# A change to a kernel

A Trainium2 kernel in raw Bass. Each change is traced through the code before it is run; then its result is given, and at the end why.

## The inputs

The reference program's inputs, by name, type and shape:

~~~text
x: float32 [4096, 128]
adj: float32 [4096, 4096]
L0_gnn_x2: float32 [4096, 128]
L0_gnn_eps1: float32 [1]
L0_gnn_eps2: float32 [1]
L0_gnn_W1: float32 [3, 128, 128]
L0_gnn_b1: float32 [3, 128]
L0_gnn_W2: float32 [3, 128, 128]
L0_gnn_b2: float32 [3, 128]
L0_gnn_Wm: float32 [128, 256]
L0_gnn_bm: float32 [128]
L1_gnn_W: float32 [128, 128]
L1_gnn_b: float32 [128]
~~~

## The kernel

This version passes the check below. Parts that the changes do not touch are left out, as marked.

~~~python
from contextlib import ExitStack
import concourse.bass as bass
from concourse import mybir
F32 = mybir.dt.float32
F32R = mybir.dt.float32r
ALU = mybir.AluOpType
ACT = mybir.ActivationFunctionType
AX = mybir.AxisListType
P = 128
# ... lines 10 to 18 stand in the diff
    G = 16
    CH = N // (32 * G)
    TB = 4
    UN = CH // 2
    UC = N // UN // 4
    QS = range(CH)
    PAIRS = CH // 2
    TILES = CH * CH
    assert D == P and UC == 256
    A_v = adj.rearrange("(u g h i) (v a k) -> u h v a i g k", u=UN, g=G, h=2, i=32, v=UN, a=4)
    x_stage = [t.rearrange("(v a t j) d -> v a j t d", v=UN, a=4, t=8, j=32) for t in (x, x2)]
    y_v = y_dram.rearrange("(u a b h j) d -> u h a j b d", u=UN, a=4, b=TB, h=2, j=32)
    out_v = out.rearrange("(u a b h j) d -> u h a j b d", u=UN, a=4, b=TB, h=2, j=32)
    with ExitStack() as ctx:
        def sb(name, shape, dt=F32, c=ctx):
            return c.enter_context(nc.sbuf_tensor(name, shape, dt))
        def sem(name):
            return ctx.enter_context(nc.semaphore(name))
        Sh = sb("S_hi", [P, CH, TB, D], F32R)
        Sl = sb("S_lo", [P, CH, TB, D], F32R)
# ... lines 39 to 45 stand in the diff
        bT = sb("bias_T", [P, 2 * LAYERS])
        ax_scale = sb("ax_scale", [P, 2])
        deg_part = sb("deg_part", [P, UN, G])
        deg_quad = sb("deg_quad", [P, G])
        deg = sb("deg", [P, TB])
        deg_zero = sb("deg_zero", [P, TB])
        deg_pow = sb("deg_pow", [P, TB])
        dinv = sb("dinv", [P, TB])
        dinv_all = sb("dinv_all", [P, CH, TB])
# ... lines 55 to 60 left out
        R = sb("A_rows", [P, 2, G, UC])
        T = sb("A_cols", [P, 4, TB, G, 32])
        H = sb("A_hi", [P, 2, TB, G * 32], F32R)
        L = sb("A_lo", [P, 2, TB, G * 32], F32R)
        with ExitStack() as first:
            Xh1 = sb("x_hi", [P, CH, TB, D], F32R, first)
            Xl1 = sb("x_lo", [P, CH, TB, D], F32R, first)
            Xh2 = sb("x2_hi", [P, CH, TB, D], F32R, first)
            Xl2 = sb("x2_lo", [P, CH, TB, D], F32R, first)
# ... lines 70 to 87 stand in the diff
        masks = sem("masks")
        scale_ready = sem("scale_ready")
# ... lines 90 to 96 stand in the diff
        deg_cols, deg_summed = sem("deg_cols"), sem("deg_summed")
        merged = sem("merged")
        norm_step, pow_done, y_done = sem("norm_step"), sem("pow_done"), sem("y_done")
        yt_done, yt_ready, support = sem("yt_done"), sem("yt_ready"), sem("support")
        s_step, sh_done, sl_done, yp_done = sem("s_step"), sem("sh_done"), sem("sl_done"), sem("yp_done")
        y_stored, plain_ready = sem("y_stored"), sem("plain_ready")
        prod_ready, prod_t = sem("prod_ready"), sem("prod_t")
# ... lines 104 to 110 stand in the diff
        stage = [x_stage_buf, [t3[:, 0], t3[:, 1]], x_stage_buf, x_stage_buf]
# ... lines 112 to 155 stand in the diff
                sp.dma_start(w_stage[:, 6:8, :], Wm.rearrange("e (s d) -> e s d", s=2)).then_inc(weights_in, 16)
# ... lines 157 to 168 stand in the diff
            load_x(3)
            sp.wait_ge(deg_half, 4)
            load_rows(1, 0, 0, 3)
            sp.wait_ge(xl_done, 8)
            load_weights()
            def chunk_rows(c, u, h):
                for v in range(UN):
                    sp.wait_ge(deg_half, 8 * c + 2 * v - 2)
                    load_rows(v % 2, u, h, v)
# ... lines 178 to 181 left out
            def pair_rows(r):
                for n, (par, q) in enumerate(UNITS):
                    if isinstance(r, int) and n < 2:
                        sp.wait_ge(deg_half, TILES - 2 + 2 * n)
                    elif isinstance(r, int) and n < 4:
                        sp.wait_ge(l_used, TILES)
                    else:
                        sp.wait_ge(t_done, TILES + 16 * r + 2 * (n - 4) + 2)
                    load_rows(n % 4, r, par, q // 2)
            pair_rows(0)
            with sp.Fori(1, PAIRS) as r:
# ... lines 193 to 203 stand in the diff
                                        base=32 * s, pattern=[[-1, P]], channel_multiplier=1).then_inc(masks, 1)
                pool.wait_ge(masks, 8 + s)
            def low(dst, t, hi):
                return nc.gpsimd.tensor_tensor(dst.rearrange("p t n -> p (t n)"),
# ... lines 208 to 214 stand in the diff
                start = isinstance(c, int) and c == 0
                for q in QS:
                    n = CH * c + q
# ... lines 218 to 224 stand in the diff
            with pool.Fori(1, CH) as c:
                chunk_low(c)
            def powers2(k):
                pool.wait_ge(norm2_step, NORM2 * k + NORM2)
# ... lines 229 to 245 stand in the diff
                pair_low(r)
            powers2(CH - 2)
            powers2(CH - 1)
        @block.scalar
        def _(act):
            nc_act = nc.scalar
            act.dma_start(bm_row[:], bm.rearrange("(o d) -> o d", o=1).to_broadcast([P, D])).then_inc(consts_in, 16)
# ... lines 253 to 261 stand in the diff
                return nc_act.activation(dst.rearrange("p t n -> p (t n)"), t.rearrange("p t g i -> p (t g i)"), ACT.Copy)
            def take_ax(pc, t):
                if t == 0:
                    act.wait_ge(acc1_done, pc + 1)
                    if not (isinstance(pc, int) and pc == 0):
                        act.wait_ge(merged, pc)
                    else:
                        act.wait_ge(scale_ready, 1)
                        act.wait_ge(wt_done, 1)
                else:
                    act.wait_ge(l_used, CH * pc + CH)
                nc_act.activation(hid[:, t], acc[t][:], ACT.Copy, scale=ax_scale[:, t:t + 1]).then_inc(hid_ready, 1)
            def relu(pc, layer):
                for t in range(2):
                    act.wait_ge(hid_done, 2 * LAYERS * pc + 2 * layer + t + 1)
                    dst, src = hid[:, t], hidp[t][:]
                    if layer == LAYERS - 1:
                        dst = dst.rearrange("p (b a i) -> p a b i", a=4, b=TB)
                        src = src.rearrange("p (a b i) -> p a b i", a=4, b=TB)
                    i = LAYERS * t + layer
                    nc_act.activation(dst, src, ACT.Relu, bias=bT[:, i:i + 1]).then_inc(hid_ready, 1)
            def take_yt(pc, dst):
                act.wait_ge(yt_done, pc + 1)
                if not (isinstance(pc, int) and pc == 0):
                    act.wait_ge(support, pc)
                nc_act.activation(dst, U[:], ACT.Copy).then_inc(yt_ready, 1)
            def s_high(pc):
                act.wait_ge(s_step, SSTEP * pc + 2)
                nc_act.activation(Sh[:, pc], V[:].rearrange("p (b d) -> p b d", b=TB), ACT.Copy).then_inc(sh_done, 1)
            def store_y(pc, u, h, src):
                act.wait_ge(yp_done, pc + 1)
                for a in range(4):
                    act.dma_start(y_v[u, h, a], src[32 * a:32 * a + 32]).then_inc(y_stored, 16)
            def chunk_high(c, u=None, h=None):
                first = isinstance(c, int) and c == 0
                second = isinstance(c, int) and c == 1
# ... lines 298 to 310 stand in the diff
                            nc_act.activation(WT[:, 4:8].rearrange("p s d -> p (s d)"), hidp[1][:], ACT.Copy).then_inc(wt_ready, 1)
                            nc_act.activation(WT[:, 8], V[:, 0:P], ACT.Copy).then_inc(wt_ready, 1)
                            nc_act.activation(bT[:], V[:, P:P + 2 * LAYERS], ACT.Copy).then_inc(wt_ready, 1)
                            act.wait_ge(wt_ready, 4)
                        continue
                    pc = c - 1
                    if q == 0:
# ... lines 318 to 328 stand in the diff
                        store_y(pc - 1, u, h, S32[:, 0])
                    if q == 7:
                        take_yt(pc, S32[:, 1].rearrange("p b d -> p (b d)"))
            chunk_high(0)
            chunk_high(1)
            with act.Fori(1, UN) as u:
                for h in range(2):
# ... lines 336 to 355 stand in the diff
                act.wait_ge(out_ready, 2 * r + par + 1)
                for a in range(4):
# ... lines 358 to 375 stand in the diff
                            store_y(CH - 2, UN - 1, 0, S32[:, 0])
                        if p == 3:
# ... lines 378 to 396 stand in the diff
                            load_y(r, par)
                take_prod(r, 0)
            pair_high(0)
            with act.Fori(1, PAIRS) as r:
                pair_high(r)
            take_prod(PAIRS - 1, 1)
            store_out(PAIRS - 1, 0)
            store_out(PAIRS - 1, 1)
            for par in range(2):
                act.wait_ge(stored[par], 64 * PAIRS)
        @block.vector
# ... lines 408 to 420 stand in the diff
                                            ALU.subtract).then_inc(xl_done, 1)
            def steps(signal, base):
                count = [0]
                def step(ins):
                    count[0] += 1
                    ins.then_inc(signal, 1)
                    dve.wait_ge(signal, base + count[0])
                return step
            def moments_of(z, step):
                for i in range(TB):
                    last = nc.vector.bn_stats(stats[:, i], z[:, i])
# ... lines 432 to 440 left out
            def norm1(pc, z):
                step = steps(norm_step, NORM * pc)
                dve.wait_ge(deg_summed, pc + 1)
                for a in range(4):
                    last = nc.vector.tensor_scalar(deg[32 * a:32 * a + 32], U[32 * a:32 * a + 32, 4 * a:4 * a + 4],
                                                   1.0, None, ALU.add)
                step(last)
                step(nc.vector.tensor_scalar(deg_zero[:], deg[:], 0.0, None, ALU.is_equal))
                step(nc.vector.tensor_tensor(deg[:], deg[:], deg_zero[:], ALU.add))
                dve.wait_ge(merged, pc + 1)
                if not (isinstance(pc, int) and pc == 0):
# ... lines 452 to 459 stand in the diff
                nc.vector.tensor_tensor(dinv[:], deg_pow[:], deg_zero[:], ALU.subtract).then_inc(norm_step, 1)
                for i in range(TB):
                    last = nc.vector.tensor_scalar(z[:, i], z[:, i], mean[:, i:i + 1], rstd[:, i:i + 1],
                                                   ALU.subtract, ALU.mult)
# ... lines 464 to 477 stand in the diff
                for i in range(TB):
                    last = nc.vector.scalar_tensor_tensor(z[:, i], v4[:, i], dinv[:, i:i + 1], z[:, i], ALU.mult, ALU.add)
                last.then_inc(yp_done, 1)
            def chunk_cols(c):
                first = isinstance(c, int) and c == 0
                second = isinstance(c, int) and c == 1
# ... lines 484 to 508 stand in the diff
                                                ALU.add).then_inc(deg_cols, 1)
            dve.wait_ge(consts_in, 64)
            nc.vector.tensor_scalar(ax_scale[:], ax_scale[:], 1.0, 1.0, ALU.add, ALU.add).then_inc(scale_ready, 1)
            chunk_cols(0)
            chunk_cols(1)
            with dve.Fori(2, CH) as c:
# ... lines 515 to 521 stand in the diff
                u4 = U[:].rearrange("p (b d) -> p b d", b=TB)
                step = steps(norm2_step, NORM2 * k)
                dve.wait_ge(prod_t, k + 1)
                dve.wait_ge(y_back[par], 64 * (r + 1))
                for i in range(TB):
                    last = nc.vector.scalar_tensor_tensor(z[:, i], u4[:, i], dinv_all[:, k, i:i + 1], y_in[:, par, i],
                                                          ALU.mult, ALU.add)
                step(last)
                moments_of(z, step)
            def norm2_end(k, par):
                z = z_out[:, par]
                dve.wait_ge(pow2_done, k + 1)
                for i in range(TB):
                    last = nc.vector.tensor_scalar(z[:, i], z[:, i], mean[:, i:i + 1], rstd[:, i:i + 1],
                                                   ALU.subtract, ALU.mult)
                last.then_inc(out_ready, 1)
            def pair_cols(r, prev):
                start = isinstance(r, int)
                for p in range(16):
                    n = p // 2
                    if p % 2 == 0:
# ... lines 543 to 567 stand in the diff
                        if p == 6:
                            norm1(CH - 1, z_last)
# ... lines 570 to 584 stand in the diff
            with dve.Fori(1, PAIRS) as r:
                pair_cols(r, r - 1)
            for par in range(2):
                norm2(CH - 2 + par, PAIRS - 1, par)
                norm2_end(CH - 2 + par, par)
        @block.tensor
        def _(pe):
            mm = nc.tensor.matmul
            def transpose_weights():
# ... lines 594 to 602 stand in the diff
                for t in range(2):
                    pe.wait_ge(hid_ready, 2 * (LAYERS + 1) * pc + 2 * i + t + 1)
                    mm(hidp[t][:], WT[:, LAYERS * t + i], hid[:, t], start=True, stop=True).then_inc(hid_done, 1)
            def degrees(pc):
                pe.wait_ge(deg_cols, pc + 1)
                if not (isinstance(pc, int) and pc == 0):
                    pe.wait_ge(yt_ready, pc)
                mm(U[:, 0:G], quad_sum[:], deg_quad[:], start=True, stop=True).then_inc(deg_summed, 1)
            def merge(pc):
# ... lines 612 to 626 stand in the diff
                for i in range(TB):
                    last = mm(V[:, P * i:P * i + P], yt[:, P * i:P * i + P], WT[:, 8], start=True, stop=True)
                last.then_inc(support, 1)
            yt = S32[:, 1].rearrange("p b d -> p (b d)")
            def chunk_product(c):
                first = isinstance(c, int) and c == 0
                for q in QS:
                    n = CH * c + q
                    if first and q % 2 == 0:
                        pe.wait_ge(xl_done, q + 2)
                    pe.wait_ge(h_done, n + 1)
                    for t in range(2):
                        if q == 0 and not first:
                            pe.wait_ge(hid_ready, 2 * (LAYERS + 1) * (c - 1) + t + 1)
                        for kk in range(TB):
                            mm(acc[t][:], Xh[t][:, q, kk], H[:, q % 2, kk], start=q == 0 and kk == 0, stop=False)
                            last = mm(acc[t][:], Xl[t][:, q, kk], H[:, q % 2, kk], start=False, stop=False)
                    last.then_inc(h_used, 1)
# ... lines 645 to 647 left out
                    else:
                        if q < LAYERS:
                            layer(c - 1, q)
                        if q == 2:
                            degrees(c - 1)
                        if q == 3:
                            merge(c - 1)
                        if q == 6:
# ... lines 656 to 662 stand in the diff
                        if q == 7 and t == 0:
                            last.then_inc(acc1_done, 1)
                    last.then_inc(l_used, 1)
            chunk_product(0)
            chunk_product(1)
            with pe.Fori(2, CH) as c:
# ... lines 669 to 688 stand in the diff
                        else:
# ... lines 690 to 711 stand in the diff
                        if p == 2:
                            degrees(CH - 1)
                        if p == 4:
                            merge(CH - 1)
                        if p == 8:
# ... lines 717 to 736 stand in the diff
def kernel(**inputs):
    import numpy as np
    import concourse.bacc as bacc
    from concourse.bass_utils import run_bass_kernel_spmd as run
# ... lines 741 to 751 left out
~~~

## The check

Each version is built for the chip and then run in the instruction-level simulator with its race detector on. The run must end, and the outputs must be finite and agree with the reference within bounds. A version can fail by a data race, a semaphore race, a deadlock, NaN or inf, wrong values, a read of memory that it has not written, or a refusal by the build. The simulator fills memory that was never written with NaN and refuses most reads of bytes that still belong to an earlier tile.

## Change 1, to the kernel above

~~~diff
--- before.py
+++ after.py
@@ -10,9 +10,8 @@
 LN_EPS = 1e-5
 LAYERS = 3
 ORDER = [(0, q) for q in range(6)] + [(1, q) for q in range(6)] + [(0, 6), (0, 7), (1, 6), (1, 7)]
-KIND = ["P", "F", "P", "D", "P", "F", "P", "P"]
-KINDS = [KIND[q] for _, q in ORDER]
-PLAIN = [q for q in range(8) if KIND[q] == "F"]
+PLAIN = [1, 4, 7]
+SPLIT = [q not in PLAIN for _, q in ORDER]
 UNITS = [ORDER[p] for p in range(0, len(ORDER), 2)]
 def program(nc, x, adj, x2, eps1, eps2, W1, b1, W2, b2, Wm, bm, W, b, out, y_dram):
     N, D = x.shape
@@ -39,7 +38,7 @@
         S32 = sb("S_plain", [P, 2, TB, D])
         hid = sb("hidden", [P, 2, TB * P])
         WT = sb("weights_T", [P, 9, P])
-        ident = sb("ident", [P, P])
+        ident_r = sb("ident", [P, P], F32R)
         quad_sum = sb("quad_sum", [P, P])
         bm_row = sb("bm_row", [P, D])
         b_row = sb("b_row", [P, D])
@@ -70,18 +69,21 @@
         Xh, Xl = (Xh1, Xh2), (Xl1, Xl2)
         H2 = sb("A_hi_2", [P, TB, G * 32], F32R)
         y_in = sb("y_in", [P, 2, TB, D])
-        sb("keep_x_hi", [P, 2, TB, D])
+        S32_last = sb("S_plain_last", [P, TB, D])
+        sb("keep_x_hi", [P, TB, D])
         L2 = sb("A_lo_2", [P, TB, G * 32], F32R)
         z_out = sb("z_out", [P, 2, TB, D])
         sb("keep_x_lo", [P, 2, TB, D])
         R2 = sb("A_rows_2", [P, 2, G, UC])
+        ident = ident_r[:].bitcast(F32)
+        plain_S = dict(zip(PLAIN, (S32[:, 1], S32[:, 0], S32_last[:])))
         R_slot = [R[:, 0], R[:, 1], R2[:, 0], R2[:, 1]]
         H_slot = [H[:, 0], H[:, 1], H2[:]]
         L_slot = [L[:, 0], L[:, 1], L2[:]]
         bank = [ctx.enter_context(nc.psum_tensor(f"bank{i}", [P, 512], F32)) for i in range(6)]
         acc, hidp, V, U = bank[0:2], bank[2:4], bank[4], bank[5]
         rows_in = [sem(f"rows_in{i}") for i in range(4)]
-        x_in = [sem(f"x_in{v}") for v in range(UN)]
+        x_in = [[sem(f"x{t + 1}_in{v}") for v in range(UN)] for t in range(2)]
         weights_in = sem("weights_in")
         consts_in = sem("consts_in")
         xh_done, xl_done = sem("xh_done"), sem("xl_done")
@@ -90,7 +92,7 @@
         wt_done, wt_ready = sem("wt_done"), sem("wt_ready")
         t_done, deg_half = sem("t_done"), sem("deg_half")
         h_done = sem("h_done")
-        pool_l, dve_l = sem("pool_l"), sem("dve_l")
+        l_done = sem("l_done")
         h_used, l_used, t_used = sem("h_used"), sem("l_used"), sem("t_used")
         acc1_done = sem("acc1_done")
         hid_ready, hid_done = sem("hid_ready"), sem("hid_done")
@@ -104,7 +106,7 @@
         y_back = [sem(f"y_back{i}") for i in range(2)]
         norm2_step, pow2_done, out_ready = sem("norm2_step"), sem("pow2_done"), sem("out_ready")
         stored = [sem(f"stored{i}") for i in range(2)]
-        NORM, SSTEP, NORM2 = 11, 2, 5
+        NORM, SSTEP, NORM2 = 9, 2, 5
         x_stage_buf = [hid[:].rearrange("p t (s d) -> p (t s) d", d=D),
                        S32[:].rearrange("p t s d -> p (t s) d")]
         t3 = T[:, 3].rearrange("p t g i -> p (t g i)").rearrange("p (t s d) -> p t s d", t=2, d=D)
@@ -112,44 +114,40 @@
         w_stage = hid[:].rearrange("p t (s d) -> p (t s) d", d=D)
         w_last = S32[:, 0, 0, :]
         biases = S32[0:2 * LAYERS, 0, 1, :]
-        def before(p, kinds):
-            return sum(KINDS[i] in kinds for i in range(p))
-        NSPLIT, NPOOL, NDVE, NPLAIN = (before(16, k) for k in ("PD", "P", "D", "F"))
+        def before(p, split=True):
+            return sum(x == split for x in SPLIT[:p])
+        NSPLIT, NPLAIN = before(16), before(16, False)
+        SLOT_OF = [0, 1, 2, 0, 1, 2, 0, 1, 2, 1]
+        assert len(SLOT_OF) == NSPLIT
+        def slot_at(p):
+            return SLOT_OF[before(p)]
         def split_no(r, p):
-            return NSPLIT * r + before(p, "PD")
-        def low_made(eng, r, p):
-            if KINDS[p] == "P":
-                eng.wait_ge(pool_l, TILES + NPOOL * r + before(p, "P") + 1)
-            else:
-                eng.wait_ge(dve_l, NDVE * r + before(p, "D") + 1)
+            return NSPLIT * r + before(p)
         def slot_free(eng, r, p, used):
-            s = before(p, "PD")
-            if isinstance(r, int) and r == 0 and s < 3:
-                if s < 2:
-                    eng.wait_ge(used, TILES - 1 + s)
+            s = before(p)
+            back = next(d for d in range(1, NSPLIT) if SLOT_OF[s - d] == SLOT_OF[s])
+            if isinstance(r, int) and r == 0 and back > s:
+                if SLOT_OF[s] < 2:
+                    eng.wait_ge(used, TILES - 1 + SLOT_OF[s])
                 else:
                     eng.wait_ge(l_used, TILES)
             else:
-                eng.wait_ge(used, TILES + split_no(r, p) - 2)
-        def low_was_made(eng, r, p):
-            split = [i for i in range(16) if KINDS[i] != "F"]
-            s = before(p, "PD")
-            if s >= 3:
-                low_made(eng, r, split[s - 3])
-            elif not isinstance(r, int):
-                low_made(eng, r - 1, split[s - 3])
-            elif s < 2:
-                eng.wait_ge(pool_l, TILES - 1 + s)
+                eng.wait_ge(used, TILES + split_no(r, p) - back + 1)
+        def tile_used(eng, r, p):
+            if SPLIT[p]:
+                eng.wait_ge(l_used, TILES + split_no(r, p) + 1)
+            else:
+                eng.wait_ge(t_used, NPLAIN * r + before(p, False) + 1)
         block = ctx.enter_context(nc.Block())
         @block.sync
         def _(sp):
             def load_rows(slot, u, h, v):
                 for a in range(4):
                     sp.dma_start(R_slot[slot][32 * a:32 * a + 32], A_v[u, h, v, a]).then_inc(rows_in[slot], 16)
-            def load_x(v):
-                for t in range(2):
+            def load_x(v, ts=(0, 1)):
+                for t in ts:
                     for a in range(4):
-                        sp.dma_start(stage[v][t][32 * a:32 * a + 32], x_stage[t][v, a]).then_inc(x_in[v], 16)
+                        sp.dma_start(stage[v][t][32 * a:32 * a + 32], x_stage[t][v, a]).then_inc(x_in[t][v], 16)
             def load_weights():
                 for t, w in enumerate((W1, W2)):
                     sp.dma_start(w_stage[:, 3 * t:3 * t + 3, :], w.rearrange("l e d -> e l d")).then_inc(weights_in, 16)
@@ -157,12 +155,13 @@
                 sp.dma_start(w_last, W).then_inc(weights_in, 16)
                 for t, bias in enumerate((b1, b2)):
                     sp.dma_start(biases[LAYERS * t:LAYERS * t + LAYERS], bias).then_inc(weights_in, 16)
-            load_x(0)
+            load_x(0, [0])
             load_rows(0, 0, 0, 0)
+            load_x(0, [1])
             load_x(1)
+            load_rows(1, 0, 0, 1)
             sp.wait_ge(xl_done, 2)
             load_x(2)
-            load_rows(1, 0, 0, 1)
             sp.wait_ge(deg_half, 2)
             load_rows(0, 0, 0, 2)
             sp.wait_ge(xl_done, 6)
@@ -193,11 +192,11 @@
                 pair_rows(r)
         @block.gpsimd
         def _(pool):
-            nc.gpsimd.memset(ident[:], 0.0).then_inc(masks, 1)
+            nc.gpsimd.memset(ident, 0.0).then_inc(masks, 1)
             nc.gpsimd.memset(quad_sum[:], 0.0).then_inc(masks, 1)
             nc.gpsimd.memset(minus_half[:], -0.5).then_inc(masks, 1)
             pool.wait_ge(masks, 2)
-            nc.gpsimd.affine_select(out=ident[:], in_=ident[:], compare_op=ALU.not_equal, fill=1.0, base=0,
+            nc.gpsimd.affine_select(out=ident_r[:], in_=ident, compare_op=ALU.not_equal, fill=1.0, base=0,
                                     pattern=[[-1, P]], channel_multiplier=1).then_inc(masks, 1)
             for s in range(-3, 4):
                 nc.gpsimd.affine_select(out=quad_sum[:], in_=quad_sum[:], compare_op=ALU.not_equal, fill=1.0,
@@ -208,7 +207,7 @@
                                                t.rearrange("p t g i -> p (t g i)"),
                                                hi.rearrange("p t n -> p (t n)").bitcast(F32), ALU.subtract)
             def powers(pc):
-                pool.wait_ge(norm_step, NORM * pc + 10)
+                pool.wait_ge(norm_step, NORM * pc + NORM - 1)
                 nc.gpsimd.tensor_tensor(rstd[:], var_eps[:], minus_half[:], ALU.pow).then_inc(pow_done, 1)
                 nc.gpsimd.tensor_tensor(deg_pow[:], deg[:], minus_half[:], ALU.pow).then_inc(pow_done, 1)
             def chunk_low(c):
@@ -218,7 +217,7 @@
                     pool.wait_ge(h_done, n + 1)
                     if not (start and q < 2):
                         pool.wait_ge(l_used, n - 1)
-                    low(L[:, q % 2], T[:, q % 4], H[:, q % 2]).then_inc(pool_l, 1)
+                    low(L[:, q % 2], T[:, q % 4], H[:, q % 2]).then_inc(l_done, 1)
                     if q == 5 and not start:
                         powers(c - 1)
             chunk_low(0)
@@ -229,17 +228,17 @@
                 nc.gpsimd.tensor_tensor(rstd[:], var_eps[:], minus_half[:], ALU.pow).then_inc(pow2_done, 1)
             def pair_low(r):
                 start = isinstance(r, int)
-                for p, kind in enumerate(KINDS):
-                    if kind == "P":
-                        s = before(p, "PD") % 3
+                for p in range(16):
+                    if SPLIT[p]:
+                        s = slot_at(p)
                         pool.wait_ge(h_done, TILES + split_no(r, p) + 1)
                         slot_free(pool, r, p, l_used)
-                        low(L_slot[s], T[:, p % 4], H_slot[s]).then_inc(pool_l, 1)
+                        low(L_slot[s], T[:, p % 4], H_slot[s]).then_inc(l_done, 1)
                     if start and p == 6:
                         powers(CH - 1)
-                    if not start and p == 4:
+                    if not start and p == 0:
                         powers2(2 * r - 2)
-                    if not start and p == 8:
+                    if not start and p == 5:
                         powers2(2 * r - 1)
             pair_low(0)
             with pool.Fori(1, PAIRS) as r:
@@ -253,9 +252,9 @@
             act.dma_start(b_row[:], b.rearrange("(o d) -> o d", o=1).to_broadcast([P, D])).then_inc(consts_in, 16)
             for t, e in enumerate((eps1, eps2)):
                 act.dma_start(ax_scale[:, t:t + 1], e.rearrange("(o d) -> o d", o=1).to_broadcast([P, 1])).then_inc(consts_in, 16)
-            def x_high(v):
-                act.wait_ge(x_in[v], 128)
-                for t in range(2):
+            def x_high(v, ts=(0, 1)):
+                for t in ts:
+                    act.wait_ge(x_in[t][v], 64)
                     dst = Xh[t][:, 2 * v:2 * v + 2].rearrange("p h b d -> p b h d")
                     nc_act.activation(dst, stage[v][t].rearrange("p (b h) d -> p b h d", h=2), ACT.Copy).then_inc(xh_done, 1)
             def high(dst, t):
@@ -298,13 +297,15 @@
                 for q in QS:
                     n = CH * c + q
                     if first and q % 2 == 0:
-                        x_high(q // 2)
+                        x_high(q // 2, [0] if q == 0 else (0, 1))
                     act.wait_ge(t_done, n + 1)
                     if not (first and q < 2):
                         act.wait_ge(h_used, n - 1)
-                        act.wait_ge(pool_l, n - 1)
+                        act.wait_ge(l_done, n - 1)
                     high(H[:, q % 2], T[:, q % 4]).then_inc(h_done, 1)
                     if first:
+                        if q == 0:
+                            x_high(0, [1])
                         if q == 7:
                             act.wait_ge(wt_done, 1)
                             nc_act.activation(WT[:, 0:4].rearrange("p s d -> p (s d)"), hidp[0][:], ACT.Copy).then_inc(wt_ready, 1)
@@ -318,11 +319,11 @@
                         take_ax(pc, 0)
                         take_ax(pc, 1)
                     if q == 1:
+                        if not second:
+                            s_high(pc - 1)
                         relu(pc, 0)
                     if q == 2:
                         relu(pc, 1)
-                        if not second:
-                            s_high(pc - 1)
                     if q == 3:
                         relu(pc, 2)
                     if q == 4 and not second:
@@ -336,20 +337,21 @@
                     chunk_high(2 * u + h, u - 1, h)
             def take_prod(r, par):
                 k = 2 * r + par
-                act.wait_ge(l_used, TILES + split_no(r, ORDER.index((par, CH - 1))) + 1)
+                tile_used(act, r, ORDER.index((par, CH - 1)))
                 if isinstance(r, int) and r == 0:
-                    act.wait_ge(support, CH)
-                    act.wait_ge(y_stored, 64 * CH)
-                elif par == 0:
+                    if par == 0:
+                        act.wait_ge(support, CH)
+                    else:
+                        act.wait_ge(y_stored, 64 * CH)
+                else:
                     act.wait_ge(prod_t, k - 1)
-                else:
-                    act.wait_ge(prod_t, k)
                 nc_act.activation(hid[:, par].rearrange("p (b a i) -> p a b i", a=4, b=TB),
                                   acc[par][:].rearrange("p (a b i) -> p a b i", a=4, b=TB), ACT.Copy).then_inc(prod_ready, 1)
             def load_y(r, par):
                 k = 2 * r + par
                 if not (isinstance(r, int) and r == 0):
                     act.wait_ge(norm2_step, NORM2 * (k - 2) + 1)
+                act.wait_ge(y_stored, 64 * k + 64)
                 for a in range(4):
                     act.dma_start(y_in[32 * a:32 * a + 32, par], y_v[r, par, a]).then_inc(y_back[par], 16)
             def store_out(r, par):
@@ -358,18 +360,18 @@
                     act.dma_start(out_v[r, par, a], z_out[32 * a:32 * a + 32, par]).then_inc(stored[par], 16)
             def pair_high(r):
                 start = isinstance(r, int)
-                for p, kind in enumerate(KINDS):
-                    if kind != "F":
+                for p in range(16):
+                    if SPLIT[p]:
                         act.wait_ge(t_done, TILES + 16 * r + p + 1)
                         slot_free(act, r, p, h_used)
-                        low_was_made(act, r, p)
-                        high(H_slot[before(p, "PD") % 3], T[:, p % 4]).then_inc(h_done, 1)
+                        slot_free(act, r, p, l_done)
+                        high(H_slot[slot_at(p)], T[:, p % 4]).then_inc(h_done, 1)
                     if start:
                         if p == 0:
                             take_ax(CH - 1, 0)
                             take_ax(CH - 1, 1)
+                        if p == 1:
                             s_high(CH - 2)
-                        if p == 1:
                             relu(CH - 1, 0)
                         if p == 2:
                             relu(CH - 1, 1)
@@ -378,19 +380,20 @@
                             relu(CH - 1, 2)
                         if p == 9:
                             take_yt(CH - 1, hid[:, 0])
-                        if p == 10:
+                        if p == 11:
                             s_high(CH - 1)
+                        if p == 14:
                             store_y(CH - 1, UN - 1, 1, hid[:, 1].rearrange("p (b d) -> p b d", b=TB))
-                            act.wait_ge(y_stored, 64 * CH)
-                            act.wait_ge(l_used, TILES)
                     else:
-                        if p == 2:
+                        if p == 0:
                             take_prod(r - 1, 1)
-                        if p == 8:
+                        if p == 5:
                             store_out(r - 1, 0)
-                        if p == 10:
+                        if p == 9:
                             store_out(r - 1, 1)
                     if p == 13:
+                        if start:
+                            act.wait_ge(l_used, TILES)
                         for par in range(2):
                             if not start:
                                 act.wait_ge(stored[par], 64 * r)
@@ -408,13 +411,9 @@
         def _(dve):
             def transpose_tile(slot, half, src):
                 return nc.vector.transpose(T[:, slot], src.rearrange("p g (b h j) -> p h b g j", h=2, j=32)[:, half])
-            def low(dst, t, hi):
-                return nc.vector.tensor_tensor(dst.rearrange("p t n -> p (t n)"),
-                                               t.rearrange("p t g i -> p (t g i)"),
-                                               hi.rearrange("p t n -> p (t n)").bitcast(F32), ALU.subtract)
-            def x_low(v):
-                dve.wait_ge(xh_done, 2 * v + 2)
-                for t in range(2):
+            def x_low(v, ts=(0, 1)):
+                for t in ts:
+                    dve.wait_ge(xh_done, 2 * v + t + 1)
                     hi = Xh[t][:, 2 * v:2 * v + 2].rearrange("p h b d -> p b h d").bitcast(F32)
                     lo = Xl[t][:, 2 * v:2 * v + 2].rearrange("p h b d -> p b h d")
                     nc.vector.tensor_tensor(lo, stage[v][t].rearrange("p (b h) d -> p b h d", h=2), hi,
@@ -452,8 +451,6 @@
                     dve.wait_ge(y_stored, 64 * pc)
                 step(nc.vector.tensor_tensor(z, V[:].rearrange("p (b d) -> p b d", b=TB),
                                              bm_row[:].unsqueeze(1).to_broadcast([P, TB, D]), ALU.add))
-                step(nc.vector.tensor_tensor(z, z, Xh1[:, pc].bitcast(F32), ALU.add))
-                step(nc.vector.tensor_tensor(z, z, Xl1[:, pc].bitcast(F32), ALU.add))
                 moments_of(z, step)
             def norm1_end(pc, z):
                 dve.wait_ge(pow_done, 2 * pc + 2)
@@ -464,14 +461,15 @@
                 last.then_inc(y_done, 1)
                 dve.wait_ge(norm_step, NORM * pc + NORM)
                 nc.vector.tensor_copy(dinv_all[:, pc], dinv[:])
-            def support_end(pc, z):
-                v4 = V[:].rearrange("p (b d) -> p b d", b=TB)
+            v4 = V[:].rearrange("p (b d) -> p b d", b=TB)
+            def support_scale(pc):
                 step = steps(s_step, SSTEP * pc)
                 dve.wait_ge(support, pc + 1)
                 step(nc.vector.tensor_tensor(v4, v4, b_row[:].unsqueeze(1).to_broadcast([P, TB, D]), ALU.add))
                 for i in range(TB):
                     last = nc.vector.tensor_scalar(v4[:, i], v4[:, i], dinv[:, i:i + 1], None, ALU.mult)
-                step(last)
+                last.then_inc(s_step, 1)
+            def support_end(pc, z):
                 dve.wait_ge(sh_done, pc + 1)
                 nc.vector.tensor_tensor(Sl[:, pc], v4, Sh[:, pc].bitcast(F32), ALU.subtract).then_inc(sl_done, 1)
                 dve.wait_ge(y_done, pc + 1)
@@ -484,25 +482,30 @@
                 for q in QS:
                     n, u = CH * c + q, q // 2
                     if first and q % 2 == 0:
-                        x_low(u)
+                        x_low(u, [0] if q == 0 else (0, 1))
                     if first and q == 2:
                         dve.wait_ge(xl_done, 4)
                     if q % 2 == 0:
                         dve.wait_ge(rows_in[u % 2], 64 * (2 * c + u // 2 + 1))
                     if not (first and q < 4):
-                        dve.wait_ge(pool_l, n - 3)
+                        dve.wait_ge(l_done, n - 3)
                     transpose_tile(q % 4, q % 2, R_slot[u % 2]).then_inc(t_done, 1)
+                    if q == 0 and first:
+                        x_low(0, [1])
                     if q == 0 and not first:
                         dve.wait_ge(deg_cols, c)
                     half = slice(8 * (q % 2), 8 * (q % 2) + 8)
                     nc.vector.tensor_reduce(deg_part[:, u, half], R_slot[u % 2][:, half], AX.X, ALU.add).then_inc(deg_half, 1)
+                    if q == 1 and not (first or second):
+                        support_scale(c - 2)
                     if q == 2 and not (first or second):
                         support_end(c - 2, S32[:, 0])
+                    if q == 5 and not first:
+                        norm1(c - 1, S32[:, 0])
                     if q == 6 and not first:
-                        norm1(c - 1, S32[:, 0])
+                        norm1_end(c - 1, S32[:, 0])
                     if q == 7:
                         if not first:
-                            norm1_end(c - 1, S32[:, 0])
                             dve.wait_ge(deg_summed, c)
                         dve.wait_ge(deg_half, CH * c + CH)
                         nc.vector.tensor_reduce(deg_quad[:], deg_part[:].rearrange("p u g -> p g u"), AX.X,
@@ -515,7 +518,7 @@
                 chunk_cols(c)
             def plain(i):
                 q = PLAIN[i]
-                nc.vector.tensor_tensor(S32[:, 1 - i], Sh[:, q].bitcast(F32), Sl[:, q].bitcast(F32),
+                nc.vector.tensor_tensor(plain_S[q], Sh[:, q].bitcast(F32), Sl[:, q].bitcast(F32),
                                         ALU.add).then_inc(plain_ready, 1)
             def norm2(k, r, par):
                 z = z_out[:, par]
@@ -543,25 +546,20 @@
                         loads = 16 if n % 4 < 2 else 0
                         dve.wait_ge(rows_in[n % 4], 64 * (loads + 2 * r + n // 4 + 1))
                     if start and p < 4:
-                        dve.wait_ge(pool_l, TILES - 3 + p)
+                        dve.wait_ge(l_done, TILES - 3 + p)
                     else:
                         rr, pp = (r, p - 4) if p >= 4 else (r - 1, p + 12)
-                        if KINDS[pp] == "F":
-                            dve.wait_ge(t_used, NPLAIN * rr + before(pp, "F") + 1)
+                        if SPLIT[pp]:
+                            dve.wait_ge(l_done, TILES + split_no(rr, pp) + 1)
                         else:
-                            low_made(dve, rr, pp)
+                            tile_used(dve, rr, pp)
                     transpose_tile(p % 4, p % 2, R_slot[n % 4]).then_inc(t_done, 1)
-                    if p > 0 and KINDS[p - 1] == "D":
-                        s = before(p - 1, "PD") % 3
-                        dve.wait_ge(h_done, TILES + split_no(r, p - 1) + 1)
-                        slot_free(dve, r, p - 1, l_used)
-                        low(L_slot[s], T[:, (p - 1) % 4], H_slot[s]).then_inc(dve_l, 1)
                     if start:
-                        if p == 0:
+                        if p == 1:
+                            support_scale(CH - 2)
+                            plain(0)
+                        if p == 2:
                             support_end(CH - 2, S32[:, 0])
-                            dve.wait_ge(support, CH - 1)
-                            dve.wait_ge(sl_done, CH - 1)
-                            plain(0)
                         if p == 3:
                             dve.wait_ge(y_stored, 64 * (CH - 1))
                             plain(1)
@@ -570,15 +568,20 @@
                         if p == 8:
                             norm1_end(CH - 1, z_last)
                         if p == 11:
+                            support_scale(CH - 1)
+                        if p == 12:
                             support_end(CH - 1, z_last)
+                            dve.wait_ge(sl_done, CH)
+                            dve.wait_ge(l_used, TILES)
+                            plain(2)
                     else:
+                        if p == 1:
+                            norm2(2 * r - 2, r - 1, 0)
                         if p == 3:
-                            norm2(2 * r - 2, r - 1, 0)
+                            norm2_end(2 * r - 2, 0)
                         if p == 5:
-                            norm2_end(2 * r - 2, 0)
+                            norm2(2 * r - 1, r - 1, 1)
                         if p == 8:
-                            norm2(2 * r - 1, r - 1, 1)
-                        if p == 10:
                             norm2_end(2 * r - 1, 1)
             z_last = hid[:, 1].rearrange("p (b d) -> p b d", b=TB)
             pair_cols(0, None)
@@ -594,9 +597,9 @@
                 pe.wait_ge(weights_in, 96)
                 pe.wait_ge(masks, 11)
                 for i in range(8):
-                    nc.tensor.transpose(hidp[i // 4][:, P * (i % 4):P * (i % 4) + P], w_stage[:, i], ident[:])
-                nc.tensor.transpose(V[:, 0:P], w_last, ident[:])
-                nc.tensor.transpose(V[:, P:P + 2 * LAYERS], biases, ident[0:2 * LAYERS, 0:2 * LAYERS]).then_inc(wt_done, 1)
+                    nc.tensor.transpose(hidp[i // 4][:, P * (i % 4):P * (i % 4) + P], w_stage[:, i], ident)
+                nc.tensor.transpose(V[:, 0:P], w_last, ident)
+                nc.tensor.transpose(V[:, P:P + 2 * LAYERS], biases, ident_r[0:2 * LAYERS, 0:2 * LAYERS].bitcast(F32)).then_inc(wt_done, 1)
             def layer(pc, i):
                 if i == 0 and isinstance(pc, int) and pc == 0:
                     pe.wait_ge(wt_ready, 4)
@@ -612,15 +615,17 @@
                 pe.wait_ge(hid_ready, 2 * (LAYERS + 1) * (pc + 1))
                 if not (isinstance(pc, int) and pc == 0):
                     pe.wait_ge(yp_done, pc)
+                mm(V[:], ident_r[:], Xh1[:, pc].rearrange("p b d -> p (b d)"), start=True, stop=False)
+                mm(V[:], ident_r[:], Xl1[:, pc].rearrange("p b d -> p (b d)"), start=False, stop=False)
                 for i in range(TB):
                     for t in range(2):
                         last = mm(V[:, P * i:P * i + P], hid[:, t, P * i:P * i + P], WT[:, 2 * LAYERS + t],
-                                  start=t == 0, stop=t == 1)
+                                  start=False, stop=(i, t) == (TB - 1, 1))
                 last.then_inc(merged, 1)
             def transpose_y(pc, z):
                 pe.wait_ge(y_done, pc + 1)
                 for i in range(TB):
-                    last = nc.tensor.transpose(U[:, P * i:P * i + P], z[:, i], ident[:])
+                    last = nc.tensor.transpose(U[:, P * i:P * i + P], z[:, i], ident)
                 last.then_inc(yt_done, 1)
             def supports(pc, yt):
                 pe.wait_ge(yt_ready, pc + 1)
@@ -656,7 +661,7 @@
                             transpose_y(c - 1, S32[:, 0])
                         if q == 7:
                             supports(c - 1, yt)
-                    pe.wait_ge(pool_l, n + 1)
+                    pe.wait_ge(l_done, n + 1)
                     for t in range(2):
                         for kk in range(TB):
                             last = mm(acc[t][:], Xh[t][:, q, kk], L[:, q % 2, kk], start=False, stop=q == 7 and kk == TB - 1)
@@ -669,20 +674,19 @@
                 chunk_product(c)
             def transpose_product(k, par):
                 pe.wait_ge(prod_ready, k + 1)
-                if par == 1:
+                if isinstance(k, int) and k == 0:
+                    pe.wait_ge(yt_ready, CH)
+                else:
                     pe.wait_ge(norm2_step, NORM2 * (k - 1) + 1)
                 for i in range(TB):
-                    last = nc.tensor.transpose(U[:, P * i:P * i + P], hid[:, par, P * i:P * i + P], ident[:])
+                    last = nc.tensor.transpose(U[:, P * i:P * i + P], hid[:, par, P * i:P * i + P], ident)
                 last.then_inc(prod_t, 1)
             def pair_product(r):
                 start = isinstance(r, int)
                 for p, (par, q) in enumerate(ORDER):
-                    if start and p == 0:
-                        pe.wait_ge(sh_done, CH - 1)
-                        pe.wait_ge(sl_done, CH - 1)
-                    if start and p == 13:
-                        pe.wait_ge(sh_done, CH)
-                        pe.wait_ge(sl_done, CH)
+                    if start and q in (0, CH - 2):
+                        pe.wait_ge(sh_done, CH - 2 if q == 0 else CH - 1)
+                        pe.wait_ge(sl_done, CH - 2 if q == 0 else CH - 1)
                     if q == 0:
                         if start:
                             pe.wait_ge(hid_ready, 2 * (LAYERS + 1) * (CH - 1) + par + 1)
@@ -690,22 +694,21 @@
                             pe.wait_ge(prod_ready, 2 * r - 1 + par)
                     first, end = q == 0, q == 7
                     a = acc[par][:]
-                    if KINDS[p] == "F":
-                        i = PLAIN.index(q)
+                    if SPLIT[p]:
+                        slot = slot_at(p)
+                        pe.wait_ge(h_done, TILES + split_no(r, p) + 1)
+                        for kk in range(TB):
+                            mm(a, Sh[:, q, kk], H_slot[slot][:, kk], start=first and kk == 0, stop=False)
+                            last = mm(a, Sl[:, q, kk], H_slot[slot][:, kk], start=False, stop=False)
+                        last.then_inc(h_used, 1)
+                    else:
                         pe.wait_ge(t_done, TILES + 16 * r + p + 1)
                         if start:
-                            pe.wait_ge(plain_ready, i + 1)
+                            pe.wait_ge(plain_ready, PLAIN.index(q) + 1)
                         for kk in range(TB):
-                            last = mm(a, S32[:, 1 - i, kk], T[:, p % 4, kk].rearrange("p g i -> p (g i)"),
-                                      start=False, stop=False)
+                            last = mm(a, plain_S[q][:, kk], T[:, p % 4, kk].rearrange("p g i -> p (g i)"),
+                                      start=False, stop=end and kk == TB - 1)
                         last.then_inc(t_used, 1)
-                    else:
-                        s = before(p, "PD") % 3
-                        pe.wait_ge(h_done, TILES + split_no(r, p) + 1)
-                        for kk in range(TB):
-                            mm(a, Sh[:, q, kk], H_slot[s][:, kk], start=first and kk == 0, stop=False)
-                            last = mm(a, Sl[:, q, kk], H_slot[s][:, kk], start=False, stop=False)
-                        last.then_inc(h_used, 1)
                     if start:
                         if p in (0, 1, 2):
                             layer(CH - 1, p)
@@ -717,20 +720,18 @@
                             transpose_y(CH - 1, hid[:, 1].rearrange("p (b d) -> p b d", b=TB))
                         if p == 9:
                             supports(CH - 1, hid[:, 0])
-                    else:
-                        if p == 0:
-                            transpose_product(2 * r - 2, 0)
-                        if p == 6:
-                            transpose_product(2 * r - 1, 1)
-                    if KINDS[p] != "F":
-                        low_made(pe, r, p)
+                    elif p == 2:
+                        transpose_product(2 * r - 1, 1)
+                    if p == 14:
+                        transpose_product(2 * r, 0)
+                    if SPLIT[p]:
+                        pe.wait_ge(l_done, TILES + split_no(r, p) + 1)
                         for kk in range(TB):
-                            last = mm(a, Sh[:, q, kk], L_slot[s][:, kk], start=False, stop=end and kk == TB - 1)
+                            last = mm(a, Sh[:, q, kk], L_slot[slot][:, kk], start=False, stop=False)
                         last.then_inc(l_used, 1)
             pair_product(0)
             with pe.Fori(1, PAIRS) as r:
                 pair_product(r)
-            transpose_product(CH - 2, 0)
             transpose_product(CH - 1, 1)
 _INS = ["x", "adj", "L0_gnn_x2", "L0_gnn_eps1", "L0_gnn_eps2", "L0_gnn_W1", "L0_gnn_b1", "L0_gnn_W2", "L0_gnn_b2",
         "L0_gnn_Wm", "L0_gnn_bm", "L1_gnn_W", "L1_gnn_b"]
~~~

### Trace

**Step 1. Hunks in order.**
- Constants: `PLAIN = [1, 4, 7]`, `SPLIT`.
- Buffers: `ident_r` as F32R; new `S32_last`; `keep_x_hi` halved; `plain_S`.
- Semaphores: `x_in[t][v]`; `l_done` replaces `pool_l`/`dve_l`; `NORM` 11 to 9.
- Helpers: `SLOT_OF`, `slot_free`, `tile_used`.
- SP: load order. Pool: `ident` through F32R, all lows, powers moved.
- ACT: `x_high` by `t`; `s_high` earlier; waits of `take_prod` and `load_y`; `pair_high` positions, with a `y_stored` wait removed.
- DVE: two adds leave `norm1`; `support_scale` split out; `plain(2)`; positions.
- PE: `merge` adds x through the identity; `transpose_product` moves; plain tiles may end a group.

**Step 2. Sizes and slots.**
UC == 256 gives N = 4096, CH = 8, UN = 4, PAIRS = 4, TILES = 64. Split positions are p = 0,2,3,5,6,8,9,11,12,14, so NSPLIT = 10 and NPLAIN = 6, matching the assert.

Do the `back` values wrap correctly? For s = 0..9 they are 4,2,4,3,3,3,3,3,3,2. At r = 1, s = 0 waits for 64+10-4+1 = 71, the count after s = 6 of r = 0, which is slot 0's last user. At r = 0, s = 0 waits for 63 (tile 62 in H[:,0]), s = 1 for 64, s = 2 for `l_used` 64, and s = 3 for 65. These hold.

**Step 3. Reused memory.**
The freed x region holds H2 at 0-8 KiB, y_in at 8-12, S32_last at 12-14 and keep_x_hi at 14-16. Xh1 chunks are 2 KiB, so chunk 7 is kept and S32_last covers chunk 6.

Does `merge(6)` still read chunk 6 when `plain(2)` writes? `plain(2)` follows `dve.wait_ge(l_used, TILES)`, and `merge(6)` precedes that matmul on PE, where the Trainium skill's TensorE page says matmuls complete in program order. Chunk 7, read by `merge(7)`, is untouched, and keep_x_lo still covers chunks 6 and 7 of Xl1.

**Step 4. Identity and merge.**
Memset writes `ident` as F32, then affine_select rewrites all of it as F32R. PE waits `masks` 11 before the first transposes.

`merge` starts with one 512-column matmul, `start=True`, on V, which is exactly one bank. Every later matmul has `start=False` and adds where that first one set the bits. V is free by `pe.wait_ge(yp_done, pc)`. The layout "(b d)" agrees with the old DVE adds, and Xh and Xl are already F32R values.

`norm1` had 3+3+m steps plus one and NORM = 11, so m = 4. Now 3+1+4+1 = 9, and powers wait for 8. The count agrees.

**Step 5. First chunk.**
`x_high(0,[0])` gives xh_done 1, and `x_low(0,[0])` waits for 1. DVE transposes tile 0, ACT makes `high` 0 and then `x_high(0,[1])`, and DVE's `x_low(0,[1])` waits for 2. There is no cycle. Each `x_in[t][v]` receives 4×16 = 64, the value waited for. `load_x(2)` reuses hid and S32 after xl_done 2, after both reads.

**Step 6. Middle chunk c = 4.**
DVE q = 1 runs `support_scale(2)`, which waits support 3 from PE chunk 3, q = 7. ACT q = 1 runs `s_high(2)`, waiting s_step 6. DVE q = 2 waits sh_done 3, and yp_done becomes 3. PE `merge(3)` at q = 3 needs yp_done 3. `norm1(3)` at q = 5 needs merged 4 and y_stored 192; that store is issued on ACT at q = 4. `norm1_end` at q = 6 follows Pool's powers at q = 5. It is acyclic.

**Step 7. Pair r = 0.**
Does `plain(0)` overwrite S32[:,1] while `supports(6)` reads it? `support_scale(6)` just before it waits support 7, so no. Sl[:,1] was written at chunk 3, and DVE has since waited on `merged`, which PE raised after a later yp_done. `plain(1)` waits y_stored 448.

DVE runs `norm1(7)` at p = 6 after `merge(7)` at PE p = 4, and powers are at Pool p = 6. `transpose_y` at PE p = 8 follows y_done from DVE p = 8. `take_yt` is at ACT p = 9, `support_scale(7)` at DVE p = 11, `support_end(7, z_last)` at DVE p = 12, and `plain(2)` comes before PE p = 13. PE waits sh_done/sl_done 7 at q = 6. This progresses without a cycle.

**Step 8. Last y store.**
z_last is hid[:,1]. ACT at p = 14 runs `store_y(CH - 1, UN - 1, 1, hid[:, 1]...)`: four DMAs that read hid[:,1] and bring y_stored to 512. The removed line after the old store was `act.wait_ge(y_stored, 64 * CH)`.

Who now waits for 512 before hid[:,1] is rewritten? The next writer is `take_prod(·, 1)`. Its body has `if isinstance(r, int) and r == 0:` with `else: act.wait_ge(y_stored, 64 * CH)` for par 1. The calls are `take_prod(r, 0)` at the end of `pair_high`, `take_prod(r - 1, 1)` under `else` of `if start`, and `take_prod(PAIRS - 1, 1)`.

The call for product k = 1 sits inside `act.Fori(1, PAIRS)`. There r is not an int, which `start = isinstance(r, int)` relies on, so r - 1 is not an int either. The last call has r = 3. The branch holding the y_stored wait is never reached.

**Step 9. First loop trip by hand.**
At r = 1, p = 0, ACT waits t_done 64+16+1 = 81 and the slot waits, then makes `high`. Then comes `take_prod(0, 1)`: `tile_used` at p = 15 is plain, giving t_used ≥ 0+5+1 = 6. The `else` waits prod_t ≥ k-1 = 0, already true. Then `nc_act.activation(hid[:, par]...)` writes hid[:,1].

Could another wait supply the order? `load_y(0, ·)` waits for 64 and 128, and stands at p = 13, before the store. In DVE, `norm1` and `plain(1)` wait for at most 448. `load_y(1, ·)` waits for 192 and 256, later, at p = 13. The first wait for 512 is `load_y(3, 1)`. So neither t_done 81 nor t_used 6 derives from the store's completion.

Does issue on the same ACT queue help? The Trainium skill's DMA page says the completion semaphore is the ordering an author has, and that only its full count means the data has landed. The store's read of hid[:,1] and the activation's write are therefore unordered.

**Step 10. Remaining places.**
hid[:,0] in `take_prod(0, 0)` is closed by support 8. For k ≥ 2, prod_t ≥ k-1 covers the earlier transpose of the same half. U for product 0 is closed by yt_ready 8, and for later ones by `norm2_step`, NORM2(k-1)+1. PE p = 14 waits prod_ready 1, which ACT gives after p = 15, a plain position with no `high`; no cycle. T slots follow l_done or t_used.

**Step 11. Weighing.**
One fault stands. The y store of chunk 7 reads hid[:,1] while `take_prod(0, 1)` may overwrite it, because the only wait for y_stored 512 before it lies on a dead branch. Even if timing lets the DMA finish first, nothing orders the two, so the race detector should report it. No earlier fault was found. The forecast is a data race on hid[:,1].

Verdict before the run: it fails with a data race (chance of passing: 6 in 100).

### Result

The version failed with a data race.

~~~text
RaceCondition: Single-core race (core 0)
WRITE(hidden) without proper synchronization with prior op READ(hidden) that updates y_stored to 464, but this WRITE only waited on y_stored >= 448. The prior op is SDMA packets on HWDGE queue of Activation (qActDynamicHW) engines 0,1,2,3,4,5,6,7,8,9,10,11,12,13,14,15 (#40 on engine 0).
Prior Instruction I-1246 : ACT DMACopy wait:S[yp_done]>=8 out=[dt.float32@y_scratch_set+397312:[[128, 32], [8192, 4], [1, 128]]] in=[dt.float32@hidden_set+512:[[1024, 32], [128, 4], [1, 128]]] queue=qActDynamicHW mode=Copy oob_is_err=True cce_op=AluOpType.bypass single_packet=False ant_dge_precooked=True  update:S[y_stored]+=16
Current Instruction I-1280 : ACT Activation wait:S[prod_t]>=R[Activation_tmp_1277] out=[dt.float32@hidden_set+512:[[1024, 128], [32, 4], [128, 4], [1, 32]]] in=[dt.float32@bank1_set:[[512, 128], [1, 512]], 0, 1, 0] func=ActivationFunctionType.Copy  update:S[prod_ready]++1
~~~

## Trying a fix

Steps 8 and 9 already found this. Current I-1280 is `take_prod(0, 1)` writing hid[:,1]; prior I-1246 is the first DMA of the chunk 7 store, raising y_stored from 448 to 464. The 512 wait sits on a branch no call reaches, so it moves to every par 1 call.

~~~diff
--- before.py
+++ after.py
@@ -340,9 +340,8 @@
                 tile_used(act, r, ORDER.index((par, CH - 1)))
                 if isinstance(r, int) and r == 0:
-                    if par == 0:
-                        act.wait_ge(support, CH)
-                    else:
+                    act.wait_ge(support, CH)
+                else:
+                    if par == 1:
                         act.wait_ge(y_stored, 64 * CH)
-                else:
                     act.wait_ge(prod_t, k - 1)
                 nc_act.activation(hid[:, par].rearrange("p (b a i) -> p a b i", a=4, b=TB),
~~~

Every write of hid[:,1] by `take_prod` now follows all 8 × 64 = 512 increments of y_stored, so the four store DMAs have finished reading. ACT issues those DMAs at p = 14 of pair 0, before the first such wait, so no cycle arises, and later trips find 512 already reached. No buffer or count changes. The remaining risk is a second fault hidden behind this one; recounting the slots, prod_t and norm2_step shows none. Chance of passing: 88 in 100.

The patched version passed the check.

The run confirms that the wait for 512 before each par 1 write in `take_prod` orders the store's reads first, and that the patched version passes the whole check; it was not run on a chip. It cures the fault, leaves the store at p == 14, where the change put it, and adds no wait right behind the store. The waits after the first trip are already met. A call with integer r = 0 and par 1 would still skip the wait, though no printed call makes one.

## Why change 1 failed

The deciding rule is the one step 9 takes from the Trainium skill's DMA page: a DMA's data is settled only at its full completion count. A chip therefore has the same unordered read and write, and chunk 7 of y could be corrupted; this was not run on a chip, and timing may hide it.

Before the change, ACT waited for the full count of `y_stored` right after its store at p == 10, and again in `take_prod(0, 0)`. The change removed the first wait and put the second on the branch that no call takes.

The trace in hindsight. Steps 8 and 9 decided it: the dead branch, then the first loop trip with `prod_t` ≥ 0 and no route to 512.

Recounted: back values 4,2,4,3,3,3,3,3,3,2; counts 71 and 65; `t_done` 81; `t_used` 6; NORM 9; s_step 6; the `load_y` waits 64 to 512. All agree.

One inference in step 2 is false: `UC == 256` holds for every N that is a multiple of 1024, because UN is then N / 1024, so the assert does not give N = 4096. CH = 8 is what `ORDER` and the stop at `q == 7` assume, and the message agrees: 397312 / 128 is row 3104, the start of chunk 7 at u = 3, h = 1. The numbers that follow in the trace stand. Step 4's m = 4 rests partly on left-out lines of `moments_of`, though NORM2 = 5 gives the same figure. The first run stopped at the race, so it did not test what comes after it; the patched version keeps the lines of steps 5 to 7 and 10 and passes.

To carry over. When the wait for a DMA's completion is moved or removed, find the next write of the buffer that the DMA reads and confirm that this write is ordered after a wait for the full count. Where that wait stands on a branch of a helper, list every call with its actual arguments to see which calls reach it.
